# LSTM residual over a sequence, then a demodulated linear residual layer

A Trainium2 kernel in raw Bass, and a series of changes to it. Each change is traced through the code, then its result is given.

The kernel runs a 1024-step LSTM over two batch rows with 256 features split into two halves `j`, then a second layer whose weight is scaled by the condition and normalised. Tensor accumulates the hidden-state matmuls onto PSUM columns that vector has preloaded with the input sums and the bias (`carry_pair`, `carry_forget`, `carry_outs`), four steps per loop body. Scalar applies sigmoid and tanh, taking the tanh of gate g as a sigmoid of doubled inputs, and vector forms each cell with one `tensor_tensor_scan` and each hidden state with one product into `hst`. Gpsimd adds the hidden state into `xh`, spreads later inputs into `xp` and prepares the second layer's weights, while sync and scalar move data. Counting semaphores such as `h_ready`, `fsum_ready`, `fgate_ready`, `cell_ready` and `factors_ready` order the five engines.

## The reference

~~~python
import numpy as np
import jax
import jax.numpy as jnp
def _softmax(x, axis=-1):
    return jax.nn.softmax(x, axis=axis)
def _gelu(x):
    return jax.nn.gelu(x, approximate=True)
def _silu(x):
    return jax.nn.silu(x)
def _sigmoid(x):
    return jax.nn.sigmoid(x)
def _layernorm(x, axis=-1, eps=1e-05):
    m = jnp.mean(x, axis=axis, keepdims=True)
    v = jnp.var(x, axis=axis, keepdims=True)
    return (x - m) / jnp.sqrt(v + eps)
def _scatter_add(tgt, idx, src, axis=0):
    return tgt.at[idx].add(src)
def _segment_sum(src, seg, n):
    return jax.ops.segment_sum(src, seg, n)
kernel_name = 'mk_cond_resid_d2_seqx_r4_0dcb30'
def setup_inputs(seed: int=0):
    np.random.seed(seed)
    _w = jnp.asarray
    def _rec_inputs():
        import jax
        import jax.numpy as jnp
        _rk = jax.random.key(seed)
        x = -0.000125 + 0.9999 * jax.random.normal(jax.random.fold_in(_rk, 1), (2, 1024, 256), jnp.float32)
        _lenS = 1024 - jax.random.randint(jax.random.fold_in(_rk, 7), (2,), 0, max(1, 1024 // 4) + 1, jnp.int32)
        _lenS2 = 1024 - jax.random.randint(jax.random.fold_in(_rk, 8), (2,), 0, max(1, 1024 // 4) + 1, jnp.int32)
        cond_1024 = -0.00493535 + 1.00056 * jax.random.normal(jax.random.fold_in(_rk, 11), (2, 256), jnp.float32)
        return (x, cond_1024)
    x, cond_1024 = _rec_inputs()
    def _L0_cond_setup():
        import jax, jax.numpy as jnp
        import numpy as np
        N, T, D, H = (64, 128, 256, 256)
        def lstm_scan(x, h0, Wx, Wh, b):
            xW = jnp.einsum('ntd,dg->ntg', x, Wx) + b
            Hdim = h0.shape[1]
            c0 = jnp.zeros_like(h0)
            def step(carry, xw_t):
                prev_h, prev_c = carry
                a = xw_t + prev_h @ Wh
                i = jax.nn.sigmoid(a[:, :Hdim])
                f = jax.nn.sigmoid(a[:, Hdim:2 * Hdim])
                o = jax.nn.sigmoid(a[:, 2 * Hdim:3 * Hdim])
                g = jnp.tanh(a[:, 3 * Hdim:])
                next_c = f * prev_c + i * g
                next_h = o * jnp.tanh(next_c)
                return ((next_h, next_c), next_h)
            _, hs = jax.lax.scan(step, (h0, c0), jnp.swapaxes(xW, 0, 1))
            return jnp.swapaxes(hs, 0, 1)
        key = jax.random.key(seed)
        k1, k2, k3, k4 = jax.random.split(key, 4)
        x = jax.random.normal(k1, (N, T, D), dtype=jnp.float32)
        h0 = jax.random.normal(k2, (N, H), dtype=jnp.float32)
        Wx = jax.random.normal(k3, (D, 4 * H), dtype=jnp.float32) / np.sqrt(D)
        Wh = jax.random.normal(k4, (H, 4 * H), dtype=jnp.float32) / np.sqrt(H)
        b = jnp.zeros((4 * H,), dtype=jnp.float32)
        return {'x': x, 'h0': h0, 'Wx': Wx, 'Wh': Wh, 'b': b}
    _L0_cond_all = _L0_cond_setup()
    _L0_cond_in = {k: v for k, v in _L0_cond_all.items() if k in ('Wx', 'Wh', 'b')}
    del _L0_cond_all
    def _L1_cond_setup():
        import jax, jax.numpy as jnp
        import numpy as np
        IN_FEATURES = 256
        OUT_FEATURES = 256
        BATCH = 32
        SEQ = 256
        EPS = 1e-08
        key = jax.random.key(seed)
        k1, k2, k3 = jax.random.split(key, 3)
        Efou = jax.random.normal(k1, (BATCH, SEQ, IN_FEATURES), dtype=jnp.float32)
        y = jax.random.normal(k2, (BATCH, IN_FEATURES), dtype=jnp.float32)
        weight = jax.random.normal(k3, (IN_FEATURES, OUT_FEATURES), dtype=jnp.float32)
        return {'Efou': Efou, 'y': y, 'weight': weight}
    _L1_cond_all = _L1_cond_setup()
    _L1_cond_in = {k: v for k, v in _L1_cond_all.items() if k in ('weight',)}
    del _L1_cond_all
    return {'x': x, 'cond_1024': cond_1024, 'L0_cond_Wx': _L0_cond_in['Wx'], 'L0_cond_Wh': _L0_cond_in['Wh'], 'L0_cond_b': _L0_cond_in['b'], 'L1_cond_weight': _L1_cond_in['weight']}
def reference(x, cond_1024, L0_cond_Wx, L0_cond_Wh, L0_cond_b, L1_cond_weight):
    import jax
    import jax.numpy as jnp
    def _L0_cond_ref(x, h0, Wx, Wh, b):
        import jax, jax.numpy as jnp
        import numpy as np
        N, T, D, H = (64, 128, 256, 256)
        def lstm_scan(x, h0, Wx, Wh, b):
            xW = jnp.einsum('ntd,dg->ntg', x, Wx) + b
            Hdim = h0.shape[1]
            c0 = jnp.zeros_like(h0)
            def step(carry, xw_t):
                prev_h, prev_c = carry
                a = xw_t + prev_h @ Wh
                i = jax.nn.sigmoid(a[:, :Hdim])
                f = jax.nn.sigmoid(a[:, Hdim:2 * Hdim])
                o = jax.nn.sigmoid(a[:, 2 * Hdim:3 * Hdim])
                g = jnp.tanh(a[:, 3 * Hdim:])
                next_c = f * prev_c + i * g
                next_h = o * jnp.tanh(next_c)
                return ((next_h, next_c), next_h)
            _, hs = jax.lax.scan(step, (h0, c0), jnp.swapaxes(xW, 0, 1))
            return jnp.swapaxes(hs, 0, 1)
        return lstm_scan(x, h0, Wx, Wh, b)
    def _L1_cond_ref(Efou, y, weight):
        import jax, jax.numpy as jnp
        import numpy as np
        IN_FEATURES = 256
        OUT_FEATURES = 256
        BATCH = 32
        SEQ = 256
        EPS = 1e-08
        scale = 1.0 / np.sqrt(np.float32(weight.shape[0]))
        ys = y * scale
        d = jax.lax.rsqrt(jnp.einsum('bi,io->bo', ys * ys, weight * weight) + EPS)
        out = jnp.einsum('bsi,io->bso', Efou * ys[:, None, :], weight) * d[:, None, :]
        return out
    x = x + _L0_cond_ref(x, cond_1024, L0_cond_Wx, L0_cond_Wh, L0_cond_b)
    x = x + _L1_cond_ref(x, cond_1024, L1_cond_weight)
    return x
_drawn_inputs = setup_inputs
def setup_inputs(seed=0):
    import zlib
    import numpy as np
    out = dict(_drawn_inputs(seed))
    spreads = {'L0_cond_b': (0.0, 0.1)}
    factors = {}
    for name, (base, spread) in spreads.items():
        noise = np.random.default_rng([zlib.crc32(name.encode()), seed]).standard_normal(out[name].shape)
        drawn = base * np.exp(spread * noise) if base else spread * noise
        out[name] = jnp.asarray(drawn.astype(out[name].dtype))
    for name, factor in factors.items():
        out[name] = (out[name] * factor).astype(out[name].dtype)
    return out
~~~

## The kernel

This version passes the check below.

~~~python
import concourse.bass as bass
from concourse import mybir
from contextlib import ExitStack
P = 128
EPS = 1e-8
F32 = mybir.dt.float32
ACT = mybir.ActivationFunctionType
ALU = mybir.AluOpType
def build(nc, xT_in, condT_in, Wx, Wh, bC, w, outT):
    D, B, SEQ = xT_in.shape
    K = D // P
    G = 4
    Q = P // G
    I_, F_, O_, G_ = range(G)
    CELL_GATES = (I_, F_, G_)
    NG = len(CELL_GATES)
    T = 4
    ROWS = T * B
    WIDE = 16
    NBODY = SEQ // T
    SCAN = 4
    ZERO, AT_G, AT_I, ONE = range(SCAN)
    AT_HALF, AT_FC = AT_I, ONE
    AT_CELL, AT_FGATE, AT_PARTS, AT_LAST = 256, 320, 352, 384
    WARM = 26
    NOUT = 512
    NCH = SEQ // NOUT
    ctx = ExitStack()
    with ctx:
        def sb(name, shape):
            return ctx.enter_context(nc.sbuf_tensor(name, shape, F32))
        def sem(name):
            return ctx.enter_context(nc.semaphore(name))
        wx_sb = sb("wx_sb", [P, K, G * D])
        wh_sb = sb("wh_sb", [P, K, G * D])
        bias_col = sb("bias_col", [P, K, NG])
        bias_o = sb("bias_o", [P, K])
        picks = sb("picks", [P, Q])
        xh = sb("xh", [P, K, B, SEQ + 2 * T])
        xp = sb("xp", [P, K, ROWS])
        hst = sb("hst", [P, K, T * WIDE])
        adds = sb("adds", [P, K, B * SCAN])
        cell_sb = sb("cell_sb", [P, B])
        fgate_sb = sb("fgate_sb", [P, B])
        ogate_sb = sb("ogate_sb", [P, B])
        tanh_sb = sb("tanh_sb", [P, B])
        zeros = sb("zeros", [P, P])
        warmed = sb("warmed", [P, 1])
        condT = sb("condT", [P, K, B])
        ysq = sb("ysq", [P, K, B])
        yscale = sb("yscale", [P, K, B])
        w_sb = sb("w_sb", [P, K, D])
        wsq = sb("wsq", [P, K, D])
        demod = sb("demod", [P, K, B])
        wmod = sb("wmod", [P, B, K, D])
        ores = sb("ores", [P, 2, NOUT])
        pG = ctx.enter_context(nc.psum_tensor("pG", [P, K, 512], F32))
        pS = ctx.enter_context(nc.psum_tensor("pS", [P, K, 512], F32))
        pH = ctx.enter_context(nc.psum_tensor("pH", [P, K, 512], F32))
        pX = ctx.enter_context(nc.psum_tensor("pX", [P, 512], F32))
        pC = ctx.enter_context(nc.psum_tensor("pC", [P, 512], F32))
        pairs = [pG[:, j, 0:2 * WIDE].rearrange("p (n r) -> p n r", r=WIDE) for j in range(K)]
        forgets = [pH[:, j, 0:WIDE] for j in range(K)]
        cells = [[pairs[j][:, 1, :], forgets[j], pairs[j][:, 0, :]] for j in range(K)]
        outs = [pS[:, j, 0:WIDE] for j in range(K)]
        tanhc = [tanh_sb[:, :], pH[:, 1, AT_LAST:AT_LAST + B]]
        ogate = [pS[:, 0, AT_LAST:AT_LAST + B], ogate_sb[:, :]]
        parts = [pG[:, j, AT_PARTS:AT_PARTS + B * SCAN] for j in range(K)]
        cellc = [of[:, AT_CELL:AT_CELL + B * SCAN] for of in (pC[:, :], pH[:, 1, :])]
        fgate = [pH[:, 0, AT_FGATE:AT_FGATE + B], fgate_sb[:, :]]
        cprev = [cell_sb[:, :], cellc[1][:, SCAN - 1::SCAN]]
        xcells = [pX[:, j * NG * ROWS:(j + 1) * NG * ROWS].rearrange("p (n r) -> p n r", r=ROWS) for j in range(K)]
        xouts = pX[:, K * NG * ROWS:K * (NG + 1) * ROWS].rearrange("p (j r) -> p j r", r=ROWS)
        pD, pO = pS[:, 0, :], [pG[:, j, :] for j in range(K)]
        x_begun, x_loaded, cond_loaded, w_loaded, wx_loaded, wh_loaded, bias_loaded = (sem(n) for n in (
            "x_begun", "x_loaded", "cond_loaded", "w_loaded", "wx_loaded", "wh_loaded", "bias_loaded"))
        out_written = [sem(f"out_written{n}") for n in range(2)]
        buffers_zeroed, operands_ready = (sem(n) for n in ("buffers_zeroed", "operands_ready"))
        ys_ready, squares_ready, demod_summed, demod_added, demod_rooted, demod_ready, wmod_ready = (sem(n) for n in (
            "ys_ready", "squares_ready", "demod_summed", "demod_added", "demod_rooted", "demod_ready", "wmod_ready"))
        picks_zeroed, xp_ready, x_summed, zeros_ready, xh_ready, layer_summed, result_ready = (sem(n) for n in (
            "picks_zeroed", "xp_ready", "x_summed", "zeros_ready", "xh_ready", "layer_summed", "result_ready"))
        sums_ready = [sem(f"sums_ready{j}") for j in range(K)]
        osum_ready = [sem(f"osum_ready{j}") for j in range(K)]
        fsum_ready = [sem(f"fsum_ready{j}") for j in range(K)]
        fgate_ready = [sem(f"fgate_ready{j}") for j in range(K)]
        parts_ready = [sem(f"parts_ready{j}") for j in range(K)]
        bias_doubled, ones_ready = sem("bias_doubled"), sem("ones_ready")
        pair_carried = [sem(f"pair_carried{j}") for j in range(K)]
        forget_carried = [sem(f"forget_carried{j}") for j in range(K)]
        outs_carried = sem("outs_carried")
        cell_ready = [sem(f"cell_ready{j}") for j in range(K)]
        factors_ready = [sem(f"factors_ready{j}") for j in range(K)]
        h_ready = [sem(f"h_ready{j}") for j in range(K)]
        block = ctx.enter_context(nc.Block())
        XCUT = [0, 64, 384, 704, SEQ]
        UNITS = [(b, ch, o) for ch in range(NCH) for b in range(B) for o in range(K)]
        def tile(of, c, j, g):
            lo = g * D + j * P + c * Q
            return of[:, lo:lo + Q]
        def h_slot(t):
            return (WIDE + B) * t
        @block.sync
        def _(sp):
            sp.dma_start(wx_sb[:, :, :], Wx.rearrange("(k p) g -> p k g", p=P)).then_inc(wx_loaded, 16)
            for k in range(K):
                sp.dma_start(xh[:, k, :, 0:XCUT[1]], xT_in[k * P:(k + 1) * P, :, 0:XCUT[1]]).then_inc(x_begun, 16)
            sp.wait_ge(h_ready[0], 2 * T)
            for lo, hi in zip(XCUT[1:], XCUT[2:]):
                for k in range(K):
                    sp.dma_start(xh[:, k, :, lo:hi], xT_in[k * P:(k + 1) * P, :, lo:hi]).then_inc(x_loaded, 16)
            sp.dma_start(w_sb[:, :, :], w.rearrange("(k p) o -> p k o", p=P)).then_inc(w_loaded, 16)
            for n, (b, ch, o) in enumerate(UNITS):
                sp.wait_ge(result_ready, n + 1)
                sp.dma_start(outT[o * P:(o + 1) * P, b, ch * NOUT:(ch + 1) * NOUT], ores[:, n % 2, :]).then_inc(out_written[n % 2], 16)
            for n in range(2):
                sp.wait_ge(out_written[n], 16 * (len(UNITS) // 2))
        @block.gpsimd
        def _(pool):
            pool.memset(xh[:, :, :, SEQ:SEQ + 2 * T], 0.0).then_inc(xh_ready, T)
            def spread(t):
                pool.tensor_copy(xp[:, :, :].rearrange("p k (t b) -> p k b t", b=B), xh[:, :, :, t]).then_inc(xp_ready, 1)
            pool.wait_ge(x_begun, 16 * K)
            spread(slice(0, T))
            pool.wait_ge(x_summed, 1)
            spread(slice(T, 2 * T))
            def bodies(lo, hi, aside=None):
                with pool.Fori(lo, hi) as it:
                    for s in range(T):
                        for j in range(K):
                            pool.wait_ge(h_ready[j], it * T + (s + 2))
                        at = h_slot((s + 1) % T)
                        now = xh[:, :, :, bass.ds(it * T + s, 1)]
                        pool.tensor_tensor(now, now, hst[:, :, at:at + B].unsqueeze(3), ALU.add).then_inc(xh_ready, 1)
                    pool.wait_ge(x_summed, it + 2)
                    spread(bass.ds(it * T + 2 * T, T))
                    if aside is not None:
                        aside()
            def squares(k):
                pool.tensor_tensor(wsq[:, k, :], w_sb[:, k, :], w_sb[:, k, :], ALU.mult).then_inc(squares_ready, 1)
            def modulated(b, k):
                pool.tensor_tensor(wmod[:, b, k, :], w_sb[:, k, :], yscale[:, k, b:b + 1].broadcast_to([P, D]),
                                   ALU.mult).then_inc(wmod_ready, 1)
            EARLY = XCUT[1] // T - 3
            bodies(0, EARLY)
            pool.wait_ge(x_loaded, 16 * K * (len(XCUT) - 2))
            pool.wait_ge(w_loaded, 16)
            pool.wait_ge(ys_ready, 1)
            for k in range(K):
                bodies(EARLY + k, EARLY + k + 1, lambda: squares(k))
            for n in range(B * K):
                bodies(EARLY + K + n, EARLY + K + n + 1, lambda: modulated(n // K, n % K))
            bodies(EARLY + K + B * K, NBODY)
        @block.scalar
        def _(act):
            act.dma_start(wh_sb[:, :, :], Wh.rearrange("(k p) g -> p k g", p=P)).then_inc(wh_loaded, 16)
            act.dma_start(condT[:, :, :], condT_in.rearrange("p (k b) -> p k b", k=K)).then_inc(cond_loaded, 16)
            act.dma_start(bias_col[:, :, :], bC[:, 0:K * NG].rearrange("p (j n) -> p j n", n=NG)).then_inc(bias_loaded, 16)
            act.dma_start(bias_o[:, :], bC[:, K * NG:]).then_inc(bias_loaded, 16)
            act.wait_ge(zeros_ready, 1)
            act.activation(warmed[:, :], zeros[:, 0:1], ACT.Sigmoid)
            with act.Fori(0, NBODY) as it:
                for s in range(T):
                    cols = slice(B * s, B * (s + 1))
                    for j in range(K):
                        act.wait_ge(fsum_ready[j], it * T + (s + 1))
                        act.activation(fgate[j], forgets[j][:, cols], ACT.Sigmoid).then_inc(fgate_ready[j], 1)
                        act.wait_ge(sums_ready[j], it * T + (s + 1))
                        act.activation(parts[j].rearrange("p (b n) -> p n b", n=SCAN)[:, AT_G:AT_I + 1, :],
                                       pairs[j][:, :, cols], ACT.Sigmoid).then_inc(parts_ready[j], 1)
                    def cell_tanh(j):
                        act.wait_ge(cell_ready[j], it * T + (s + 1))
                        return act.activation(tanhc[j], cellc[j][:, SCAN - 1::SCAN], ACT.Tanh, scale=2.0)
                    def out_gate(j):
                        act.wait_ge(osum_ready[j], it * T + (s + 1))
                        return act.activation(ogate[j], outs[j][:, cols], ACT.Sigmoid)
                    cell_tanh(0)
                    out_gate(0).then_inc(factors_ready[0], 1)
                    out_gate(1)
                    cell_tanh(1).then_inc(factors_ready[1], 1)
            act.wait_ge(demod_added, 1)
            act.activation(demod[:, :, :], demod[:, :, :], ACT.Sqrt).then_inc(demod_rooted, 1)
        @block.tensor
        def _(pe):
            def sum_x(to, j, g, k):
                for c in range(G):
                    last = pe.matmul(to[c * Q:(c + 1) * Q, :], tile(wx_sb[:, k, :], c, j, g), xp[:, k, :],
                                     start=(k == 0), stop=(k == K - 1), skip_group_check=True)
                return last
            def sum_x_cells(j):
                for n, g in enumerate(CELL_GATES):
                    for k in range(K):
                        last = sum_x(xcells[j][:, n, :], j, g, k)
                return last
            def sum_x_outs():
                for j in range(K):
                    for k in range(K):
                        last = sum_x(xouts[:, j, :], j, O_, k)
                return last
            def add_h(to, t, j, g, k, cs=range(G)):
                for c in cs:
                    last = pe.matmul(to[c * Q:(c + 1) * Q, :], tile(wh_sb[:, k, :], c, j, g),
                                     hst[:, k, WIDE * t:WIDE * (t + 1)], start=False, stop=True, skip_group_check=True)
                return last
            def cell(t, j, n, k, cs=range(G)):
                return add_h(cells[j][n], t, j, CELL_GATES[n], k, cs)
            def clear(of):
                for c in range(G):
                    pe.matmul(of[c * Q:(c + 1) * Q, :], picks[:, :], zeros[:, 0:of.shape[1]], start=True, stop=True)
            def filler(count, start=False):
                for _ in range(count):
                    pe.matmul(pX[0:Q, AT_CELL:AT_CELL + P], picks[:, :], zeros[:, :], start=start, stop=True, skip_group_check=True)
            pe.wait_ge(zeros_ready, 1)
            pe.wait_ge(operands_ready, 1)
            pe.wait_ge(ones_ready, 1)
            for j in range(K):
                clear(pG[:, j, 0:2 * WIDE])
                clear(forgets[j])
                clear(outs[j])
            filler(WARM, True)
            pe.wait_ge(operands_ready, 2)
            pe.wait_ge(xp_ready, 1)
            for j in range(K):
                sum_x_cells(j)
            sum_x_outs().then_inc(x_summed, 1)
            pe.wait_ge(operands_ready, 3)
            pe.wait_ge(pair_carried[0], 1)
            with pe.Fori(0, NBODY) as it:
                for s in range(T):
                    pe.wait_ge(h_ready[0], it * T + (s + 1))
                    cell(s, 0, 0, 0)
                    cell(s, 0, 2, 0)
                    if s == 0:
                        pe.wait_ge(forget_carried[0], it + 1)
                    cell(s, 0, 1, 0)
                    if s == 0:
                        pe.wait_ge(pair_carried[1], it + 1)
                    cell(s, 1, 0, 0)
                    pe.wait_ge(h_ready[1], it * T + (s + 1))
                    cell(s, 0, 1, 1).then_inc(fsum_ready[0], 1)
                    cell(s, 0, 0, 1)
                    cell(s, 0, 2, 1).then_inc(sums_ready[0], 1)
                    if s == 0:
                        pe.wait_ge(forget_carried[1], it + 1)
                    cell(s, 1, 1, 0)
                    cell(s, 1, 1, 1).then_inc(fsum_ready[1], 1)
                    cell(s, 1, 2, 0)
                    cell(s, 1, 0, 1)
                    cell(s, 1, 2, 1).then_inc(sums_ready[1], 1)
                    if s == 0:
                        pe.wait_ge(outs_carried, it + 1)
                    for j in range(K):
                        add_h(outs[j], s, j, O_, 0)
                        add_h(outs[j], s, j, O_, 1).then_inc(osum_ready[j], 1)
                    if s == 0:
                        pe.wait_ge(xp_ready, it + 2)
                        sum_x_cells(0)
                    elif s == 1:
                        sum_x_cells(1)
                    elif s == 2:
                        filler(1)
                        sum_x_outs().then_inc(x_summed, 1)
                    else:
                        pe.wait_ge(xh_ready, it * T + (2 * T - 1))
            pe.wait_ge(squares_ready, K)
            pe.wait_ge(outs_carried, NBODY + 1)
            pe.wait_ge(h_ready[0], SEQ + 1)
            for o in range(K):
                for k in range(K):
                    last = pe.matmul(pD[:, o * B:(o + 1) * B], wsq[:, k, o * P:(o + 1) * P], ysq[:, k, :],
                                     start=(k == 0), stop=(k == K - 1))
            last.then_inc(demod_summed, 1)
            pe.wait_ge(wmod_ready, B * K)
            pe.wait_ge(xh_ready, T + SEQ)
            for n, (b, ch, o) in enumerate(UNITS):
                if n >= 2:
                    pe.wait_ge(result_ready, n - 1)
                for k in range(K):
                    last = pe.matmul(pO[n % 2][:, :], wmod[:, b, k, o * P:(o + 1) * P],
                                     xh[:, k, b, ch * NOUT:(ch + 1) * NOUT], start=(k == 0), stop=(k == K - 1))
                last.then_inc(layer_summed, 1)
        @block.vector
        def _(dve):
            dve.memset(picks[:, :], 0.0).then_inc(picks_zeroed, 1)
            dve.memset(zeros[:, :], 0.0).then_inc(zeros_ready, 1)
            dve.wait_ge(picks_zeroed, 1)
            dve.memset(picks[0:1, 0:1], 1.0).then_inc(operands_ready, 1)
            dve.memset(adds[:, :, :], 0.0).then_inc(buffers_zeroed, 1)
            dve.memset(cprev[0], 0.0).then_inc(buffers_zeroed, 1)
            dve.memset(cprev[1], 0.0).then_inc(buffers_zeroed, 1)
            for j in range(K):
                dve.memset(parts[j], 0.0).then_inc(buffers_zeroed, 1)
            dve.memset(hst[:, :, :], 0.0).then_inc(buffers_zeroed, 1)
            dve.wait_ge(buffers_zeroed, 6)
            dve.memset(adds[:, :, AT_G::SCAN], 1.0)
            dve.memset(adds[:, :, AT_HALF::SCAN], -0.5)
            for j in range(K):
                last = dve.memset(parts[j][:, ONE::SCAN], 1.0)
            last.then_inc(ones_ready, 1)
            dve.wait_ge(cond_loaded, 16)
            dve.tensor_scalar(yscale[:, :, :], condT[:, :, :], 1.0 / D ** 0.5, None, ALU.mult).then_inc(ys_ready, 1)
            dve.wait_ge(ys_ready, 1)
            dve.tensor_tensor(ysq[:, :, :], yscale[:, :, :], yscale[:, :, :], ALU.mult)
            g_cols = slice(G_ * D, (G_ + 1) * D)
            dve.wait_ge(bias_loaded, 16 * 2)
            dve.tensor_scalar(bias_col[:, :, 2:3], bias_col[:, :, 2:3], 2.0, None,
                              ALU.mult).then_inc(bias_doubled, 1)
            dve.wait_ge(wx_loaded, 16)
            dve.tensor_scalar(wx_sb[:, :, g_cols], wx_sb[:, :, g_cols], 2.0, None, ALU.mult).then_inc(operands_ready, 1)
            dve.wait_ge(wh_loaded, 16)
            dve.tensor_scalar(wh_sb[:, :, g_cols], wh_sb[:, :, g_cols], 2.0, None, ALU.mult).then_inc(operands_ready, 1)
            for j in range(K):
                dve.tensor_copy(hst[:, j, h_slot(0):h_slot(0) + B], condT[:, j, :]).then_inc(h_ready[j], 1)
            def carry_pair(j):
                dve.tensor_tensor(pairs[j][:, ::-1, 0:ROWS], xcells[j][:, ::2, :], bias_col[:, j, ::2].unsqueeze(2).broadcast_to([P, 2, ROWS]),
                                  ALU.add).then_inc(pair_carried[j], 1)
            def carry_forget(j):
                dve.tensor_tensor(forgets[j][:, 0:ROWS], xcells[j][:, 1, :], bias_col[:, j, 1:2].broadcast_to([P, ROWS]),
                                  ALU.add).then_inc(forget_carried[j], 1)
            def carry_outs():
                dve.tensor_tensor(pS[:, :, 0:ROWS], xouts, bias_o[:, :].unsqueeze(2).broadcast_to([P, K, ROWS]),
                                  ALU.add).then_inc(outs_carried, 1)
            dve.wait_ge(bias_doubled, 1)
            dve.wait_ge(x_summed, 1)
            for j in range(K):
                carry_pair(j)
                carry_forget(j)
            carry_outs()
            with dve.Fori(0, NBODY) as it:
                for s in range(T):
                    for j in range(K):
                        dve.wait_ge(fgate_ready[j], it * T + (s + 1))
                        dve.tensor_tensor(adds[:, j, AT_FC::SCAN], fgate[j], cprev[j], ALU.mult).then_inc(parts_ready[j], 1)
                        if s == T - 1 and j == 1:
                            carry_pair(0)
                        dve.wait_ge(parts_ready[j], it * (2 * T) + 2 * (s + 1))
                        dve.tensor_tensor_scan(cellc[j], adds[:, j, :], parts[j], 0.0, ALU.add, ALU.mult).then_inc(cell_ready[j], 1)
                    for j in range(K):
                        dve.wait_ge(factors_ready[j], it * T + (s + 1))
                        at = h_slot((s + 1) % T)
                        dve.tensor_tensor(hst[:, j, at:at + B], tanhc[j], ogate[j], ALU.mult).then_inc(h_ready[j], 1)
                        if j == 0:
                            dve.tensor_copy(cprev[0], cellc[0][:, SCAN - 1::SCAN])
                            if s == T - 1:
                                carry_forget(0)
                                carry_pair(1)
                    if s == T - 1:
                        carry_forget(1)
                        carry_outs()
            dve.wait_ge(demod_summed, 1)
            dve.tensor_scalar(demod[:, :, :], pD[:, 0:K * B].rearrange("p (o b) -> p o b", o=K), EPS, None,
                              ALU.add).then_inc(demod_added, 1)
            dve.wait_ge(demod_rooted, 1)
            dve.reciprocal(demod[:, :, :], demod[:, :, :]).then_inc(demod_ready, 1)
            dve.wait_ge(demod_ready, 1)
            for n, (b, ch, o) in enumerate(UNITS):
                dve.wait_ge(layer_summed, n + 1)
                if n >= 2:
                    dve.wait_ge(out_written[n % 2], 16 * (n // 2))
                dve.scalar_tensor_tensor(out=ores[:, n % 2, :], in0=pO[n % 2][:, :], scalar=demod[:, o, b:b + 1],
                                         in1=xh[:, o, b, ch * NOUT:(ch + 1) * NOUT], op0=ALU.mult,
                                         op1=ALU.add).then_inc(result_ready, 1)
def kernel(**inputs):
    import numpy as _np
    import concourse.bacc as _bacc
    from concourse import mybir as _mybir
    from concourse.bass_utils import run_bass_kernel_spmd as _run
    x = _np.asarray(inputs["x"])
    b, seq, d = x.shape
    laid = {
        "xT": _np.ascontiguousarray(x.transpose(2, 0, 1)),
        "condT": _np.ascontiguousarray(_np.asarray(inputs["cond_1024"]).T.reshape(d // 128, 128, b).transpose(1, 0, 2).reshape(128, -1)),
        "Wx": _np.ascontiguousarray(inputs["L0_cond_Wx"]),
        "Wh": _np.ascontiguousarray(inputs["L0_cond_Wh"]),
        "bC": _np.ascontiguousarray(_np.asarray(inputs["L0_cond_b"]).reshape(4, d // 128, 128)[[0, 1, 3, 2]].transpose(2, 1, 0).reshape(128, -1)[:, [j * 4 + n for j in range(d // 128) for n in range(3)] + [j * 4 + 3 for j in range(d // 128)]]),
        "w": _np.ascontiguousarray(inputs["L1_cond_weight"]),
    }
    nc = _bacc.Bacc("TRN2", target_bir_lowering=False, num_devices=1)
    arrays, args = {}, []
    for name, a in laid.items():
        arrays[f"in_{name}_dram"] = a
        args.append(nc.dram_tensor(f"in_{name}_dram", a.shape, _mybir.dt.from_np(a.dtype), kind="ExternalInput").ap())
    args.append(nc.dram_tensor("outT_dram", (d, b, seq), _mybir.dt.float32, kind="ExternalOutput").ap())
    build(nc, *args)
    r = _run(nc, [arrays], core_ids=[0])
    return _np.ascontiguousarray(r.results[0]["outT_dram"].transpose(1, 2, 0))
~~~

## The check

Each version is built for the chip and then run in the instruction-level simulator with its race detector on. The run must end, and the outputs must be finite and agree with the reference within bounds. A version can fail by a data race (a PSUM bank conflict among them), a semaphore race, a deadlock, NaN or inf, wrong values, a read of memory that it has not written, or a refusal by the build. The simulator fills memory that was never written with NaN and refuses most reads of bytes that still belong to an earlier tile.

## Change 1, to the kernel above

~~~diff
--- before.py
+++ after.py
@@ -291,7 +291,7 @@
             for j in range(K):
                 dve.memset(parts[j], 0.0).then_inc(buffers_zeroed, 1)
             dve.memset(hst[:, :, :], 0.0).then_inc(buffers_zeroed, 1)
-            dve.wait_ge(buffers_zeroed, 6)
+            dve.wait_ge(buffers_zeroed, 5)
             dve.memset(adds[:, :, AT_G::SCAN], 1.0)
             dve.memset(adds[:, :, AT_HALF::SCAN], -0.5)
             for j in range(K):
~~~

The wait that vector performs on `buffers_zeroed` before it writes the constants into `adds` and `parts` now asks for 5 instead of 6. Two things are to be checked: whether a count of 5 still means that the memsets of `adds` and both `parts` have landed, and whether the memset of `hst` is complete before `condT` is copied into it and tensor reads it.

Vector alone increments `buffers_zeroed`: for `adds`, `cprev[0]`, `cprev[1]`, `parts[0]`, `parts[1]` and `hst`, six in all and in that program order. The Trainium skill's page on PSUM calls the vector queue strict FIFO, so the fifth increment is that of `parts[1]`. The lines behind the wait write `adds[:, :, AT_G::SCAN]`, `adds[:, :, AT_HALF::SCAN]` and `parts[j][:, ONE::SCAN]`, whose memsets are increments 1, 4 and 5. A count of 5 covers all of them.

The memset of `hst` is increment 6 and falls outside that wait. The scaling into `yscale` sits behind it in the same queue and raises `ys_ready`, so passing `dve.wait_ge(ys_ready, 1)` means that the memset of `hst` is complete. The copies `dve.tensor_copy(hst[:, j, h_slot(0):h_slot(0) + B], condT[:, j, :])` come after that wait and raise `h_ready[j]`. Tensor and gpsimd read `hst` only behind their waits on `h_ready[j]`, so the zeros and the condition are both in place for them.

Verdict: it passes the check.

Result: the version passed the check.

## Change 2, to the kernel above

~~~diff
--- before.py
+++ after.py
@@ -339,11 +339,10 @@
                         dve.wait_ge(factors_ready[j], it * T + (s + 1))
                         at = h_slot((s + 1) % T)
                         dve.tensor_tensor(hst[:, j, at:at + B], tanhc[j], ogate[j], ALU.mult).then_inc(h_ready[j], 1)
-                        if j == 0:
-                            dve.tensor_copy(cprev[0], cellc[0][:, SCAN - 1::SCAN])
-                            if s == T - 1:
-                                carry_forget(0)
-                                carry_pair(1)
+                        if s == T - 1 and j == 0:
+                            carry_forget(0)
+                            carry_pair(1)
+                    dve.tensor_copy(cell_sb[:, :], cellc[0][:, SCAN - 1::SCAN])
                     if s == T - 1:
                         carry_forget(1)
                         carry_outs()
~~~

The copy of `cellc[0]` into `cell_sb` moves from just after the `hst` product for `j == 0` to after both products of the step. Two things are to be checked: whether the copy has landed in `cell_sb` before the next step's multiply reads `cprev[0]`, and whether `carry_forget(0)` and `carry_pair(1)` still run at the point in the last step that tensor's waits assume.

In each step vector issues the two multiplies and scans, then the two `hst` products, and now the copy into `cell_sb`. For `s` below `T - 1` the next vector instruction is the following step's multiply for `j == 0`, which reads `cprev[0]`, that is `cell_sb`. Its one wait is on `fgate_ready[0]`. Scalar raises that after `fsum_ready[0]`, tensor raises `fsum_ready[0]` after `pe.wait_ge(h_ready[1], it * T + (s + 1))`, and `h_ready[1]` comes from the `hst` product for `j == 1`. That product stands ahead of the copy, so the chain vouches for vector's work through the product and stops one instruction short. The Trainium skill's VectorE page states that the drain does not make a read after a write safe between consecutive vector instructions. The read at `s == 1` races with the copy of `s == 0`.

`carry_forget(0)` and `carry_pair(1)` still follow the `j == 0` product of the last step. One increment each before the loop and one per body match tensor's waits for `it + 1`, so this place holds.

Verdict: it fails with a data race.

Result: the version failed with a data race.

~~~text
RaceCondition: Single-core race (core 0)
READ(cell_sb) without proper synchronization with prior op WRITE(cell_sb) which is DVE instruction #32, but this READ is only synchronized with DVE instructions through #31.
Prior Instruction I-1001 : DVE TensorCopy out=[dt.float32@cell_sb_set:[[2, 128], [1, 2]]] in=[dt.float32@pC_set+259:[[512, 128], [4, 2]]] 
Current Instruction I-1005 : DVE TensorTensor wait:S[fgate_ready0]>=R[DVE_tmp_1002] out=[dt.float32@adds_set+3:[[16, 128], [4, 2]]] in=[dt.float32@pH_set+320:[[1024, 128], [1, 2]], dt.float32@cell_sb_set:[[2, 128], [1, 2]]] op=AluOpType.mult  update:S[parts_ready0]++1
~~~

## Change 3, to the kernel above

~~~diff
--- before.py
+++ after.py
@@ -286,8 +286,7 @@
             dve.wait_ge(picks_zeroed, 1)
             dve.memset(picks[0:1, 0:1], 1.0).then_inc(operands_ready, 1)
             dve.memset(adds[:, :, :], 0.0).then_inc(buffers_zeroed, 1)
-            dve.memset(cprev[0], 0.0).then_inc(buffers_zeroed, 1)
-            dve.memset(cprev[1], 0.0).then_inc(buffers_zeroed, 1)
+            dve.memset(cell_sb[:, :], 0.0).then_inc(buffers_zeroed, 1)
             for j in range(K):
                 dve.memset(parts[j], 0.0).then_inc(buffers_zeroed, 1)
             dve.memset(hst[:, :, :], 0.0).then_inc(buffers_zeroed, 1)
~~~

The two memsets of `cprev[0]` and `cprev[1]` become one memset of `cell_sb`, with a single increment of `buffers_zeroed`. Two things are to be checked: whether the columns of `cellc[1]` that `cprev[1]` names are written before the first step's multiply reads them, and whether the increments of `buffers_zeroed` add up to the 6 that vector waits for.

`cprev[1]` is `cellc[1][:, SCAN - 1::SCAN]`, which is columns 259 and 263 of `pH[:, 1, :]`. Ahead of the loop the other writes to that bank are `clear(forgets[j])` on columns 0 to 15 and `carry_forget(1)` on columns 0 to 7. The scan into `cellc[1]` comes after the multiply that reads those two columns, and `cell_sb` is a separate SBUF buffer. The first step's multiply for `j == 1` would therefore read PSUM that nothing has written, but it lies inside the loop.

The increments of `buffers_zeroed` are one for `adds`, one for `cell_sb`, two for `parts` and one for `hst`: five. Only vector raises this semaphore, and vector itself stands at `dve.wait_ge(buffers_zeroed, 6)`. `ones_ready` is raised behind that line, so tensor stays at `pe.wait_ge(ones_ready, 1)` and never raises `x_summed` or `fsum_ready[0]`. Gpsimd waits for `x_summed`, scalar for `fsum_ready[0]`, and sync for eight increments of `h_ready[0]`, which vector makes behind its wait. All five engines are stuck before the unwritten columns are reached.

Verdict: it deadlocks.

Result: the version deadlocked.

~~~text
DeadlockException: Deadlock detected!
simulate(): machine quiescent with 60 timeline(s) still parked — deadlock:
  core 0 I-355: parked on SemWait { wait: SyncWait { sync_type: semaphore, id: 129, ant_name: Some("fsum_ready0"), wait_mode: sem_ge_reg, wait_value: None, wait_reg: Some("Activation_tmp_352") }, receive_overhead_ns: 8 }
  core 0 I-357: parked on DeviceAcquire { device: Engine { engine: Activation, component: WAIT_STAGE }, role: OTHER, parts: DeviceParts { mask: 65535, mode: 0 } }
  core 0 I-359: parked on DeviceAcquire { device: Engine { engine: Activation, component: WAIT_STAGE }, role: OTHER, parts: DeviceParts { mask: 65535, mode: 0 } }
  core 0 I-361: parked on DeviceAcquire { device: Engine { engine: Activation, component: WAIT_STAGE }, role: OTHER, parts: DeviceParts { mask: 65535, mode: 0 } }
[cut]
~~~

## Change 4, to the kernel above

This one passes the check and is taken as given; later changes start from it.

~~~diff
--- before.py
+++ after.py
@@ -326,6 +326,8 @@
                 carry_pair(j)
                 carry_forget(j)
             carry_outs()
+            def keep_cell(j):
+                dve.tensor_copy(cprev[:, j, :], cellc[j][:, SCAN - 1::SCAN])
             with dve.Fori(0, NBODY) as it:
                 for s in range(T):
                     for j in range(K):
~~~

## Change 5, on top of change 4

~~~diff
--- before.py
+++ after.py
@@ -40,8 +40,7 @@
         xp = sb("xp", [P, K, ROWS])
         hst = sb("hst", [P, K, T * WIDE])
         adds = sb("adds", [P, K, B * SCAN])
-        cell_sb = sb("cell_sb", [P, B])
-        fgate_sb = sb("fgate_sb", [P, B])
+        cprev = sb("cprev", [P, K, B])
         ogate_sb = sb("ogate_sb", [P, B])
         tanh_sb = sb("tanh_sb", [P, B])
         zeros = sb("zeros", [P, P])
@@ -66,9 +65,8 @@
         tanhc = [tanh_sb[:, :], pH[:, 1, AT_LAST:AT_LAST + B]]
         ogate = [pS[:, 0, AT_LAST:AT_LAST + B], ogate_sb[:, :]]
         parts = [pG[:, j, AT_PARTS:AT_PARTS + B * SCAN] for j in range(K)]
+        fgate = [pH[:, j, AT_FGATE:AT_FGATE + B] for j in range(K)]
         cellc = [of[:, AT_CELL:AT_CELL + B * SCAN] for of in (pC[:, :], pH[:, 1, :])]
-        fgate = [pH[:, 0, AT_FGATE:AT_FGATE + B], fgate_sb[:, :]]
-        cprev = [cell_sb[:, :], cellc[1][:, SCAN - 1::SCAN]]
         xcells = [pX[:, j * NG * ROWS:(j + 1) * NG * ROWS].rearrange("p (n r) -> p n r", r=ROWS) for j in range(K)]
         xouts = pX[:, K * NG * ROWS:K * (NG + 1) * ROWS].rearrange("p (j r) -> p j r", r=ROWS)
         pD, pO = pS[:, 0, :], [pG[:, j, :] for j in range(K)]
@@ -286,12 +284,11 @@
             dve.wait_ge(picks_zeroed, 1)
             dve.memset(picks[0:1, 0:1], 1.0).then_inc(operands_ready, 1)
             dve.memset(adds[:, :, :], 0.0).then_inc(buffers_zeroed, 1)
-            dve.memset(cprev[0], 0.0).then_inc(buffers_zeroed, 1)
-            dve.memset(cprev[1], 0.0).then_inc(buffers_zeroed, 1)
+            dve.memset(cprev[:, :, :], 0.0).then_inc(buffers_zeroed, 1)
             for j in range(K):
                 dve.memset(parts[j], 0.0).then_inc(buffers_zeroed, 1)
             dve.memset(hst[:, :, :], 0.0).then_inc(buffers_zeroed, 1)
-            dve.wait_ge(buffers_zeroed, 6)
+            dve.wait_ge(buffers_zeroed, 5)
             dve.memset(adds[:, :, AT_G::SCAN], 1.0)
             dve.memset(adds[:, :, AT_HALF::SCAN], -0.5)
             for j in range(K):
@@ -332,7 +329,7 @@
                 for s in range(T):
                     for j in range(K):
                         dve.wait_ge(fgate_ready[j], it * T + (s + 1))
-                        dve.tensor_tensor(adds[:, j, AT_FC::SCAN], fgate[j], cprev[j], ALU.mult).then_inc(parts_ready[j], 1)
+                        dve.tensor_tensor(adds[:, j, AT_FC::SCAN], fgate[j], cprev[:, j, :], ALU.mult).then_inc(parts_ready[j], 1)
                         if s == T - 1 and j == 1:
                             carry_pair(0)
                         dve.wait_ge(parts_ready[j], it * (2 * T) + 2 * (s + 1))
@@ -342,10 +339,13 @@
                         at = h_slot((s + 1) % T)
                         dve.tensor_tensor(hst[:, j, at:at + B], tanhc[j], ogate[j], ALU.mult).then_inc(h_ready[j], 1)
                         if j == 0:
-                            dve.tensor_copy(cprev[0], cellc[0][:, SCAN - 1::SCAN])
                             if s == T - 1:
                                 carry_forget(0)
+                            dve.wait_ge(cell_ready[1], it * T + (s + 1))
+                            keep_cell(1)
+                            if s == T - 1:
                                 carry_pair(1)
+                    keep_cell(0)
                     if s == T - 1:
                         carry_forget(1)
                         carry_outs()
~~~

Both previous cells move into an SBUF buffer `cprev` filled by `keep_cell`, `fgate[1]` moves into `pH`, and the `buffers_zeroed` wait becomes 5. Two things are to be checked: whether `keep_cell(1)` reads `cellc[1]` without colliding with scalar's accesses to that bank of `pH`, and whether `keep_cell(0)` has landed before the next step's multiply reads `cprev[:, 0, :]`.

`pH` is `[P, K, 512]` in F32, so `pH[:, 1, :]` is one 2 KiB bank; it holds `cellc[1]` from column 256 and `tanhc[1]` from column 384. The scan for `j == 1` raises `cell_ready[1]`. Scalar raises `factors_ready[0]`, runs `out_gate(1)`, then `cell_tanh(1)`, which waits for `cell_ready[1]` alone, reads `cellc[1]` and writes `tanhc[1]`. Vector passes `factors_ready[0]`, forms the `j == 0` product, waits for `cell_ready[1]`, which it raised itself, and reads `cellc[1]` in `keep_cell(1)`. Its wait for `factors_ready[1]` comes after that copy. One scan releases both reads and nothing orders them. The Trainium skill's PSUM page states that two engines on the same bank and quadrant collide, reads included, without arbitration, so step 0 already holds a conflict.

`keep_cell(0)` is issued behind the `j == 1` product. The next multiply waits for `fgate_ready[0]`, whose chain through `fsum_ready[0]` and `h_ready[1]` ends at that product, so `cprev[:, 0, :]` is read unordered. That second fault needs step 1; the bank conflict is met first.

Verdict: it fails with a data race.

Result: the version failed with a data race.

~~~text
PsumBankConflict: PSUM bank conflict (core 0): Activation READ(pH) and the earlier DVE READ(pH) both use PSUM bank 5, partitions 0-31, and nothing orders them: the earlier instruction is DVE instruction #30 and engine Activation is only synchronized with DVE instructions through #28. Two engines may not access one 2048-byte PSUM bank within the same 32-partition quadrant at the same time, reads included and whether or not their bytes overlap (here partitions 0-127 on DVE and 0-127 on Activation): the bank is one single-ported RAM per partition and the hardware does not arbitrate. On trn2 the NEFF runs to completion and NRT reports TRAINIUM_NC_ERROR_TYPE_PSUM_COLLISION (NRT_EXEC_COMPLETED_WITH_ERR, code 1004), a colliding read can return corrupted data and a colliding Activation or DVE write is mostly dropped; measured for every pairing of a PE write, an Activation read or write and a DVE read or write in one block, clean across quadrants and across banks. Order the two with a semaphore wait, or put them on different banks. (neuron-cc's scheduler fences such pairs, in a pass concourse does not run; Tile serializes the accesses to each PSUM bank.)
[cut]
~~~
